# Moving the K projections earlier in the attention step and the Q splits ahead of the softmax work, across the tensor, scalar, vector and sync engines

A Trainium2 kernel in raw Bass, reviewed for correctness before it was run.

## The reference

~~~python
import numpy as np
import jax
import jax.numpy as jnp
def _softmax(x, axis=-1):
    return jax.nn.softmax(x, axis=axis)
def _gelu(x):
    return jax.nn.gelu(x, approximate=True)
def _silu(x):
    return jax.nn.silu(x)
def _sigmoid(x):
    return jax.nn.sigmoid(x)
def _layernorm(x, axis=-1, eps=1e-05):
    m = jnp.mean(x, axis=axis, keepdims=True)
    v = jnp.var(x, axis=axis, keepdims=True)
    return (x - m) / jnp.sqrt(v + eps)
def _scatter_add(tgt, idx, src, axis=0):
    return tgt.at[idx].add(src)
def _segment_sum(src, seg, n):
    return jax.ops.segment_sum(src, seg, n)
kernel_name = 'mk_xattn_ffn_d1_seqx_r4_818720'
def setup_inputs(seed: int=0):
    np.random.seed(seed)
    _w = jnp.asarray
    def _rec_inputs():
        import jax
        import jax.numpy as jnp
        _rk = jax.random.key(seed)
        x = -0.0003929 + 0.9999 * jax.random.normal(jax.random.fold_in(_rk, 1), (16, 128, 1024), jnp.float32)
        _lenS = 128 - jax.random.randint(jax.random.fold_in(_rk, 7), (16,), 0, max(1, 128 // 4) + 1, jnp.int32)
        _lenS2 = 128 - jax.random.randint(jax.random.fold_in(_rk, 8), (16,), 0, max(1, 128 // 4) + 1, jnp.int32)
        _ctx_4096P = jax.random.normal(jax.random.fold_in(_rk, 11), (16, 16, 1024), jnp.float32)
        _ctx_4096c = jax.random.dirichlet(jax.random.fold_in(_rk, 511), 0.3 * jnp.ones((16,), jnp.float32), (16, 128))
        _ctx_4096t = jnp.einsum('bsk,bkd->bsd', _ctx_4096c, _ctx_4096P)
        _ctx_4096t = _ctx_4096t * jax.lax.rsqrt(jnp.mean(jnp.square(_ctx_4096t)) + 1e-12) * 0.953939
        ctx_4096 = 2.81802e-05 + 1.00001 * (_ctx_4096t + 0.3 * jax.random.normal(jax.random.fold_in(_rk, 611), (16, 128, 1024), jnp.float32))
        _validS = jnp.arange(128)[None, :] < _lenS[:, None]
        _validS2 = jnp.arange(128)[None, :] < _lenS2[:, None]
        _causal = jnp.tril(jnp.ones((128, 128), dtype=bool))
        mask_SxS2_bk0 = jnp.logical_not(jnp.broadcast_to(_validS2[0:1, :], (128, 128)))
        return (x, ctx_4096, mask_SxS2_bk0)
    x, ctx_4096, mask_SxS2_bk0 = _rec_inputs()
    def _L0_xattn_setup():
        import jax, jax.numpy as jnp
        import numpy as np
        N_HEAD = 32
        D_MODEL = 1024
        N_KV_GROUPS = 8
        D_HEAD = D_MODEL // N_HEAD
        H_PER_G = N_HEAD // N_KV_GROUPS
        KV_DIM = N_KV_GROUPS * D_HEAD
        B, S = (2, 512)
        key = jax.random.key(seed)
        ks = jax.random.split(key, 8)
        q = jax.random.normal(ks[0], (B, S, D_MODEL), dtype=jnp.float32)
        k = jax.random.normal(ks[1], (B, S, D_MODEL), dtype=jnp.float32)
        v = jax.random.normal(ks[2], (B, S, D_MODEL), dtype=jnp.float32)
        mask = jnp.tril(jnp.ones((S, S), dtype=bool))
        w_q = jax.random.uniform(ks[3], (D_MODEL, D_MODEL), dtype=jnp.float32) * 0.02
        w_k = jax.random.uniform(ks[4], (KV_DIM, D_MODEL), dtype=jnp.float32) * 0.02
        w_v = jax.random.uniform(ks[5], (KV_DIM, D_MODEL), dtype=jnp.float32) * 0.02
        w_out = jax.random.uniform(ks[6], (D_MODEL, D_MODEL), dtype=jnp.float32) * 0.02
        return {'q': q, 'k': k, 'v': v, 'w_q': w_q, 'w_k': w_k, 'w_v': w_v, 'w_out': w_out, 'mask': mask}
    _L0_xattn_all = _L0_xattn_setup()
    _L0_xattn_in = {k: v for k, v in _L0_xattn_all.items() if k in ('w_q', 'w_k', 'w_v', 'w_out')}
    del _L0_xattn_all
    def _L0_ffn_setup():
        import jax, jax.numpy as jnp
        import numpy as np
        M = 1024
        K = 1024
        def _make_2to4_mask(key, shape):
            scores = jax.random.normal(key, shape)
            g = scores.reshape(shape[0], shape[1] // 4, 4)
            rank = jnp.argsort(jnp.argsort(-jnp.abs(g), axis=-1), axis=-1)
            return (rank < 2).reshape(shape).astype(jnp.float32)
        key = jax.random.key(seed)
        k_x, k_w12, k_b12, k_w3, k_b3, k_m = jax.random.split(key, 6)
        x = jax.random.normal(k_x, (4, 512, K), dtype=jnp.float32)
        w12_dense = jax.random.normal(k_w12, (2 * M, K), dtype=jnp.float32) * (1.0 / np.sqrt(K))
        mask12 = _make_2to4_mask(k_m, (2 * M, K))
        w12 = w12_dense * mask12
        b12 = jax.random.normal(k_b12, (2 * M,), dtype=jnp.float32) * 0.01
        w3 = jax.random.normal(k_w3, (M, M), dtype=jnp.float32) * (1.0 / np.sqrt(M))
        b3 = jax.random.normal(k_b3, (M,), dtype=jnp.float32) * 0.01
        return {'x': x, 'w12': w12, 'b12': b12, 'w3': w3, 'b3': b3}
    _L0_ffn_all = _L0_ffn_setup()
    _L0_ffn_in = {k: v for k, v in _L0_ffn_all.items() if k in ('w12', 'b12', 'w3', 'b3')}
    del _L0_ffn_all
    return {'x': x, 'ctx_4096': ctx_4096, 'mask_SxS2_bk0': mask_SxS2_bk0, 'L0_xattn_w_q': _L0_xattn_in['w_q'], 'L0_xattn_w_k': _L0_xattn_in['w_k'], 'L0_xattn_w_v': _L0_xattn_in['w_v'], 'L0_xattn_w_out': _L0_xattn_in['w_out'], 'L0_ffn_w12': _L0_ffn_in['w12'], 'L0_ffn_b12': _L0_ffn_in['b12'], 'L0_ffn_w3': _L0_ffn_in['w3'], 'L0_ffn_b3': _L0_ffn_in['b3']}
def reference(x, ctx_4096, mask_SxS2_bk0, L0_xattn_w_q, L0_xattn_w_k, L0_xattn_w_v, L0_xattn_w_out, L0_ffn_w12, L0_ffn_b12, L0_ffn_w3, L0_ffn_b3):
    import jax
    import jax.numpy as jnp
    def _L0_xattn_ref(q, k, v, w_q, w_k, w_v, w_out, mask):
        import jax, jax.numpy as jnp
        import numpy as np
        N_HEAD = 32
        D_MODEL = 1024
        N_KV_GROUPS = 8
        D_HEAD = D_MODEL // N_HEAD
        H_PER_G = N_HEAD // N_KV_GROUPS
        KV_DIM = N_KV_GROUPS * D_HEAD
        B, S = (2, 512)
        b, n, _ = q.shape
        s = k.shape[1]
        query = q @ w_q.T
        key = k @ w_k.T
        value = v @ w_v.T
        query = query.reshape(b, n, N_HEAD, D_HEAD).transpose(0, 2, 1, 3)
        query = query.reshape(b, N_KV_GROUPS, H_PER_G, n, D_HEAD)
        key = key.reshape(b, s, N_KV_GROUPS, D_HEAD).transpose(0, 2, 1, 3)
        value = value.reshape(b, s, N_KV_GROUPS, D_HEAD).transpose(0, 2, 1, 3)
        scores = jnp.einsum('bghnd,bgsd->bghns', query, key) / D_HEAD ** 0.5
        scores = jnp.where(mask, scores, jnp.finfo(scores.dtype).min)
        attention = jax.nn.softmax(scores, axis=-1)
        out = jnp.einsum('bghns,bgsd->bghnd', attention, value)
        out = out.transpose(0, 3, 1, 2, 4).reshape(b, n, D_MODEL)
        return out @ w_out.T
    def _L0_ffn_ref(x, w12, b12, w3, b3):
        import jax, jax.numpy as jnp
        import numpy as np
        M = 1024
        K = 1024
        def _make_2to4_mask(key, shape):
            scores = jax.random.normal(key, shape)
            g = scores.reshape(shape[0], shape[1] // 4, 4)
            rank = jnp.argsort(jnp.argsort(-jnp.abs(g), axis=-1), axis=-1)
            return (rank < 2).reshape(shape).astype(jnp.float32)
        x12 = jnp.einsum('bsk,mk->bsm', x, w12) + b12
        x1, x2 = jnp.split(x12, 2, axis=-1)
        x4 = jax.nn.silu(x1) * x2
        return jnp.einsum('bsm,nm->bsn', x4, w3) + b3
    x = x + _L0_xattn_ref(_layernorm(x, axis=-1), ctx_4096, ctx_4096, L0_xattn_w_q, L0_xattn_w_k, L0_xattn_w_v, L0_xattn_w_out, mask_SxS2_bk0)
    x = x + _L0_ffn_ref(_layernorm(x, axis=-1), L0_ffn_w12, L0_ffn_b12, L0_ffn_w3, L0_ffn_b3)
    return x
_drawn_inputs = setup_inputs
def setup_inputs(seed=0):
    import zlib
    import numpy as np
    out = dict(_drawn_inputs(seed))
    spreads = {}
    factors = {'L0_xattn_w_out': 2.855, 'L0_ffn_b12': 30.053, 'L0_ffn_b3': 21.992}
    for name, (base, spread) in spreads.items():
        noise = np.random.default_rng([zlib.crc32(name.encode()), seed]).standard_normal(out[name].shape)
        drawn = base * np.exp(spread * noise) if base else spread * noise
        out[name] = jnp.asarray(drawn.astype(out[name].dtype))
    for name, factor in factors.items():
        out[name] = (out[name] * factor).astype(out[name].dtype)
    return out
~~~

## The kernel before

This version passed the check below.

Parts that the change does not touch are left out, as marked.

~~~python
from contextlib import ExitStack
import concourse.bass as bass
from concourse import mybir
F32 = mybir.dt.float32
F16 = mybir.dt.float16
BF16 = mybir.dt.bfloat16
U32 = mybir.dt.uint32
U8 = mybir.dt.uint8
ALU = mybir.AluOpType
ACT = mybir.ActivationFunctionType
AX_X = mybir.AxisListType.X
RMAX = bass.bass_isa.ReduceOp.max
P = 128
D = 1024
KC = D // P
SEQ = 128
HEADS, GROUPS, DH = 32, 8, 32
HPG = HEADS // GROUPS
KV = GROUPS * DH
TOK = 16 * SEQ
U = 2
AB = U * SEQ
NB = TOK // AB
FB = 512
NF = TOK // FB
FT = FB // P
M = D
MC = M // P
HALF = 512
EPS = 1e-5
VW = DH + 2
EXPONENT = 0x7F800000
MASKED = -(2.0 ** 100)
XN_SCALE = 2.0 ** 8
W_SCALE = 2.0 ** 13
Q_FACTOR = 2.0 ** -13 * DH ** -0.5
KV_FACTOR = 2.0 ** -20
C_SCORE = 2.0 ** -14
C_OUT = 2.0 ** -19
C_HID = 2.0 ** -21
C_FFN = 2.0 ** -26
NDMA_STACK = 12
def xattn_ffn(nc, x, ctx_t, mask, wq_t, wk_t, wv_t, wo_t, w12_t, b12_t, w3_t, b3_row, out):
    x_blocks = x.rearrange("(b u p) d -> b p u d", b=NB, p=P)
    x1_dram = nc.dram_tensor("x1_scratch", (TOK, D), F32, kind="Internal").ap()
# ... lines 46 to 50 left out
    with ExitStack() as stack:
        def sb(name, shape, dt):
            return stack.enter_context(nc.sbuf_tensor(name, shape, dt))
        def sem(name):
            return stack.enter_context(nc.semaphore(name))
# ... lines 56 to 119 left out
        NW = GROUPS + 2 + 4 + MC + 4
        NSCALE = NW - (MC - 1)
        CH_Q, CH_K, CH_V, CH_O = 0, GROUPS, GROUPS + 1, GROUPS + 2
# ... lines 123 to 153 left out
        bank = [stack.enter_context(nc.psum_tensor(f"bank{i}", [P, HALF], F32)) for i in range(8)]
        B_SCORE, B_TURN, B_AV, B_ATTN_T, B_DENSE = bank[0:2], bank[2:4], bank[4], bank[5], bank[6:8]
        B_FFN = bank[4:8]
        B_XT = bank[0:4]
        s_mask, s_b12, s_b3 = sem("mask_loaded"), sem("b12_loaded"), sem("b3_loaded")
        s_wload = [sem(f"weights_loaded_{i}") for i in range(8)]
        s_wload += [sem(f"weights_loaded_{i}") if i in (11, 14, 15) else None for i in range(8, 16)]
        s_wlook, s_w12max, s_w12init = sem("w12_looked_at"), sem("w12_max_step"), sem("w12_max_init")
        s_wmax, s_wtop, s_wscale = sem("w_max_done"), sem("w_top_done"), sem("w_scale_done")
        s_whi, s_wready = sem("w_hi_done"), sem("w_ready")
        s_wscaled, s_wpool = sem("w_scaled_on_pool"), sem("w_ready_on_pool")
        s_ident, s_vinit, s_maskadd = sem("ident_done"), sem("v_init_done"), sem("mask_add_done")
        s_xfirst = sem("first_row_tile_loaded")
        s_xload, s_ctxload, s_xres = sem("x_loaded"), sem("ctx_loaded"), sem("x_res_loaded")
        s_ctxmax, s_ctxtop, s_ctxscale, s_ctx = sem("ctx_max_done"), sem("ctx_top_done"), sem("ctx_scale_done"), sem("ctx_ready")
        s_ctxhi = sem("ctx_hi_done")
        s_norm, s_stat, s_var, s_rstd = sem("norm_done"), sem("stats_done"), sem("var_done"), sem("rstd_done")
        s_xt, s_xthi, s_xn = sem("x_turned"), sem("xn_hi_done"), sem("xn_ready")
        s_dense, s_dhi, s_dread = sem("dense_done"), sem("dense_hi_done"), sem("dense_read")
        s_qst = [sem("q_stack_loaded_0"), sem("q_stack_loaded_1")]
        s_kst = sem("k_stack_loaded")
        s_score, s_sread, s_neg, s_prob = sem("score_done"), sem("score_read"), sem("neg_max_done"), sem("prob_done")
        s_pt, s_pthi, s_ptread = sem("prob_turned"), sem("prob_t_hi_done"), sem("prob_t_ready")
        s_av, s_inv, s_avread = sem("av_done"), sem("inv_sum_done"), sem("attn_ready")
        s_ot, s_othi, s_otread = sem("attn_turned"), sem("attn_t_hi_done"), sem("attn_t_ready")
        s_cout, s_x1 = sem("c_out_done"), sem("x1_stored")
        s_chain, s_alone = sem("vector_chain"), sem("waits_alone")
        s_const, s_const3 = sem("ffn_consts_done"), sem("ffn_out_consts_done")
        s_scales, s_ctxstep = sem("block_scales_done"), sem("ctx_step_done")
        s_bmax, s_btop = sem("b_max_done"), sem("b_top_done")
        s_yload, s_yres, s_yresb = sem("y_loaded"), sem("y_res_loaded"), sem("y_res_with_b3")
        s_yt, s_ythi, s_yn = sem("y_turned"), sem("yn_hi_done"), sem("yn_ready")
        s_h, s_silu, s_gated, s_hhi, s_hid = sem("h_done"), sem("silu_done"), sem("gated_done"), sem("hid_hi_done"), sem("hid_ready")
        s_y, s_yread, s_out = sem("y_done"), sem("ffn_bank_read"), sem("out_stored")
        block = stack.enter_context(nc.Block())
        def dense0(t):
            return 0 if isinstance(t, int) and t == 0 else 16 * t - 4
        Q, K, V = 0, 1, 2
        ORDER_FIRST = [(Q, m) for m in range(GROUPS)] + [(K, 0), (K, 1), (V, 0), (V, 1)]
        ORDER = [(Q, 0), (Q, 1), (Q, 2), (Q, 3), (Q, 4), (Q, 5), (K, 0), (Q, 6), (Q, 7), (K, 1), (V, 0), (V, 1)]
        K_AT, V_AT = (5, 7), (9, 10)
        def number(t, kind, i):
            return (ORDER_FIRST if isinstance(t, int) and t == 0 else ORDER).index((kind, i))
        def dense_bank(t, kind, i):
            return B_DENSE[number(t, kind, i) % 2]
        STEPS = GROUPS + 4
        CTX_SCALE_AT = 1
        ROWS_AT, ROWS_AT_END = GROUPS, 6
        def alone(engine):
            engine.sem_inc(s_alone, 1)
        chunks = []
        for m in range(GROUPS):
            chunks.append((CH_Q + m, wq_t[m], m, 1, wq[:, 0, m], wq[:, 1, m]))
        chunks.append((CH_K, wk_t, 0, 2, wk[:, 0], wk[:, 1]))
        chunks.append((CH_V, wv_t, 2, 2, wv[:, 0], wv[:, 1]))
        for k in range(4):
            quarter = [wo[:, k // 2, part, :, 256 * (k % 2):256 * (k % 2) + 256] for part in range(2)]
            chunks.append((CH_O + k, wo_t[k], 2 * (k % 2), 2, quarter[0], quarter[1]))
        for m in range(MC):
            slot = (0, 2, 8 + 3, 0, 2, 8 + 6, 8 + 7, 0)[m]
            chunks.append((CH_12 + m, w12_t[m], slot, 2 if slot < 8 else 1, w12[:, m, 0], w12[:, m, 1]))
        for k in range(4):
            quarter = [w3[:, k // 2, part, :, 256 * (k % 2):256 * (k % 2) + 256] for part in range(2)]
            chunks.append((CH_3 + k, w3_t[k], 2 * (k % 2), 2, quarter[0], quarter[1]))
        last_user, w_arrival, loads = [None] * 16, [], [0] * 16
        for n, (_, _, slot, width, _, _) in enumerate(chunks):
            free_after = [last_user[s] for s in range(slot, slot + width) if last_user[s] is not None]
            for s in range(slot, slot + width):
                last_user[s] = n
            loads[slot] += 16
            w_arrival.append((free_after, loads[slot]))
        def stage(n):
            _, _, slot, width, _, _ = chunks[n]
            if slot >= 8:
                return arena_in[:, 4096 * (slot - 8):4096 * (slot - 7)].bitcast(F32)
            if slot >= 4:
                return score[:, slot - 4, :, :].rearrange("p u n -> p (u n)")
            return wstage[:, slot * 1024:(slot + width) * 1024]
        def scale_of(n):
            return n if n <= CH_12 else CH_12 if n < CH_3 else n - (MC - 1)
        def col(n):
            return slice(scale_of(n), scale_of(n) + 1)
        W_OUT_AT = {GROUPS: CH_O + 1, GROUPS + 2: CH_O + 2, STEPS: CH_O + 3}
        W_OUT_SUM_AT = {GROUPS + 1: CH_O + 2, GROUPS + 3: CH_O + 3}
        W12_AT = {GROUPS + 1: CH_12, GROUPS + 2: CH_12 + 1, STEPS: CH_12 + 2}
        W12_ON_POOL = (CH_12 + 2, CH_12 + 4, CH_12 + 6)
        W12_AT_END = {0: CH_12 + 3, 1: CH_12 + 4, 2: CH_12 + 5, 3: CH_12 + 6, STEPS: CH_12 + 7}
        def ready(n):
            if n in W12_ON_POOL:
                return s_wpool, W12_ON_POOL.index(n) + 1
            return s_wready, sum(k not in W12_ON_POOL for k in range(n + 1))
        def split_in(t):
            if isinstance(t, int) and t == 1:
                return W_OUT_AT
            if isinstance(t, int) and t == NB - 1:
                return W12_AT
            if isinstance(t, int) and t == NB:
                return W12_AT_END
            return {}
        def rows_dst(t):
            if isinstance(t, int) and t >= NB:
                return yn[:, :, :, AB * (t - NB):AB * (t - NB) + AB]
            return xn
        @block.sync
        def _(sp):
            def load_chunk(n):
                for last in sorted(set(w_arrival[n][0])):
                    sp.wait_ge(*ready(last))
                if n == CH_12 + 2:
                    sp.wait_ge(s_dense, dense0(NB - 1) + number(NB - 1, Q, GROUPS - 1) + 1)
                if n in (CH_12 + 5, CH_12 + 6):
                    sp.wait_ge(s_dense, dense0(NB - 1) + GROUPS + 4)
                sp.dma_start(stage(n), chunks[n][1]).then_inc(s_wload[chunks[n][2]], 16)
            def load_ctx(t):
                sp.wait_ge(s_ctx, 4 * t)
                alone(sp)
                sp.dma_start(ctx_in[:, :], ctx_t[bass.ds(t, 1)].rearrange("o p n -> (o p) n")).then_inc(s_ctxload, 16)
            def stack_q(t, half):
                sp.wait_ge(s_dread, dense0(t) + number(t, Q, 4 * half + 3) + 1)
                for j in range(HPG):
                    for r, part in ((0, 0), (1, 1), (2, 0)):
                        sp.dma_start(q_stack[DH * r:DH * r + DH, 4 * half:4 * half + 4, j, :],
                                     q_part[DH * j:DH * j + DH, half, part]).then_inc(s_qst[half], 16)
            def stack_k(t):
                sp.wait_ge(s_dread, dense0(t) + number(t, K, 1) + 1)
                for g in range(4):
                    for r, part in ((0, 0), (1, 0), (2, 1)):
                        sp.dma_start(k_stack[DH * r:DH * r + DH, :, g, :],
                                     k_part[DH * g:DH * g + DH, part]).then_inc(s_kst, 16)
            def load_x(t):
                sp.wait_ge(s_xt, 4 * t)
                alone(sp)
                rows = at(x1_blocks, t - NB) if isinstance(t, int) and t >= NB else at(x_blocks, t)
                sp.dma_start(x_in, rows).then_inc(s_xload, 16)
            def store_x1(t):
                sp.wait_ge(s_dread, dense0(t + 1) if not (isinstance(t, int) and t == NB) else dense0(t) + 4)
                alone(sp)
                sp.dma_start(at(x1_blocks, t - 1), x_res).then_inc(s_x1, 16)
                if not (isinstance(t, int) and t == NB):
                    sp.wait_ge(s_x1, 16 * t)
                    alone(sp)
                    sp.dma_start(x_res, at(x_blocks, t)).then_inc(s_xres, 16)
            def iteration(t, early=(), late=(), tail=()):
                load_x(t + 1)
                for n in early:
                    load_chunk(n)
                for half in range(2):
                    sp.wait_ge(s_score, 16 * (t - 1) + 8 * half + 8)
                    alone(sp)
                    stack_q(t, half)
                    if half == 0 and not (isinstance(t, int) and t == NB - 1):
                        load_ctx(t + 1)
                for n in late:
                    load_chunk(n)
                sp.wait_ge(s_score, 16 * t)
                alone(sp)
                stack_k(t)
                for n in tail:
                    load_chunk(n)
            sp.dma_start(x_in[:, 0], x_blocks[0, :, 0]).then_inc(s_xfirst, 16)
            sp.dma_start(x_in[:, 1], x_blocks[0, :, 1]).then_inc(s_xload, 16)
            load_chunk(0)
            load_chunk(1)
            sp.dma_start(mask_u8[:, :], mask).then_inc(s_mask, 16)
# ... lines 318 to 372 left out
            sp.dma_start(b3_all, b3_row.broadcast_to([P, D])).then_inc(s_b3, 16)
            sp.wait_ge(s_dense, dense0(NB) + 4)
            sp.dma_start(y_res, at(x1_ffn, 0)).then_inc(s_yres, 16)
            ffn_block(0, True)
# ... lines 377 to 380 left out
        def _(pool):
# ... lines 382 to 384 left out
            def chunk_lo(n):
                _, _, _, _, hi, lo = chunks[n]
                i = W12_ON_POOL.index(n)
                src = stage(n)
                pool.wait_ge(s_whi, n + 1)
# ... lines 390 to 402 left out
            def split_ctx(t, k):
# ... lines 404 to 406 left out
                if k == 0:
                    pool.wait_ge(s_ctxscale, t + 1)
                    if not (isinstance(t, int) and t == 0):
                        pool.wait_ge(s_dense, dense0(t))
                pool.tensor_tensor(hi, ctx_in[:, cols], spread, ALU.mult).then_inc(s_ctxhi, 1)
                pool.wait_ge(s_ctxhi, 8 * t + 2 * k + 1)
# ... lines 413 to 475 left out
        def _(act):
            w12_free = {CH_12: number(NB - 1, Q, GROUPS - 1) + 1, CH_12 + 5: number(NB - 1, K, 1) + 1,
                        CH_12 + 6: GROUPS + 4}
            def high(n):
# ... lines 480 to 484 left out
                if n in w12_free:
                    act.wait_ge(s_dense, dense0(NB - 1) + w12_free[n])
                if n == CH_3:
                    act.wait_ge(s_dense, dense0(NB) + 4)
                act.activation(hi, stage(n).rearrange("p (c o) -> p c o", c=KC), ACT.Copy,
                               scale=w_scale[:, col(n)]).then_inc(s_whi, 1)
# ... lines 491 to 495 left out
            def turned_hi(t):
                for q in range(4):
# ... lines 498 to 502 left out
                    if q == 0 and not (isinstance(t, int) and t in (0, NB + 1)):
                        act.wait_ge(s_dense, dense0(t - 1) + number(t - 1, Q, GROUPS - 1) + 1)
                    act.activation(rows_dst(t)[:, 0, 4 * h:4 * h + 4, P * u:P * u + P],
                                   B_XT[q][:, :].rearrange("p (c n) -> p c n", c=4), ACT.Copy).then_inc(s_xthi, 1)
            def q_hi(t, m):
                if m % 4 == 0 and not (isinstance(t, int) and t == 0):
                    act.wait_ge(s_qst[m // 4], 16 * NDMA_STACK * t)
                act.wait_ge(s_dense, dense0(t) + number(t, Q, m) + 1)
                act.activation(q_part[:, m // 4, 0, m % 4], dense_bank(t, Q, m)[:, 0:AB], ACT.Copy,
                               scale=Q_FACTOR).then_inc(s_dhi, 1)
            def k_hi(t, b):
                if b == 0 and not (isinstance(t, int) and t == 0):
                    act.wait_ge(s_kst, 16 * NDMA_STACK * t)
                act.wait_ge(s_dense, dense0(t) + number(t, K, b) + 1)
                act.activation(k_part[:, 0, b], dense_bank(t, K, b)[:, 0:AB], ACT.Copy, scale=KV_FACTOR).then_inc(s_dhi, 1)
            def v_hi(t, u, attend):
                if u == 0 and attend:
                    act.wait_ge(s_av, 8 * t)
                act.wait_ge(s_dense, dense0(t) + GROUPS + 2 + u + 1)
                act.activation(v_aug[:, 0, u, :, 0:DH], B_DENSE[u][:, 0:KV].rearrange("p (g w) -> p g w", g=GROUPS),
                               ACT.Copy, scale=KV_FACTOR).then_inc(s_dhi, 1)
            def exps(a, m, u):
                act.wait_ge(s_neg, 8 * a + m + 1)
                for j in range(HPG):
                    s = score[:, m % 4, u, SEQ * j:SEQ * j + SEQ]
                    ins = act.activation(s, s, ACT.Exp, bias=neg_max[:, m % 4, HPG * u + j:HPG * u + j + 1],
                                         scale=c_score[:, m:m + 1])
                ins.then_inc(s_prob, 1)
            def prob_hi(a, m):
                for u in range(U):
                    if u == 0 and m >= 2:
                        act.wait_ge(s_av, 8 * a + m - 1)
                    act.wait_ge(s_pt, 16 * a + 2 * m + u + 1)
                    act.activation(prob_t[:, m % 2, 0, u], B_TURN[u][:, :], ACT.Copy).then_inc(s_pthi, 1)
            def attn_hi(t, m):
                a = t - 1
                act.wait_ge(s_ot, 8 * a + m + 1)
                if m == 0:
                    act.wait_ge(s_dense, dense0(t))
                act.activation(attn_t[:, 0, m], B_ATTN_T[:, 0:AB], ACT.Copy).then_inc(s_othi, 1)
            def iteration(t, project, attend):
                a = t - 1
                split = split_in(t)
                for s in range(STEPS):
                    if attend and 1 <= s <= GROUPS:
                        exps(a, s - 1, 0)
                    if attend and 2 <= s < GROUPS + 2:
                        prob_hi(a, s - 2)
                    if s in split:
                        high(split[s])
                    if attend and 4 <= s:
                        attn_hi(t, s - 4)
                    if project and 1 <= s <= GROUPS:
                        q_hi(t, s - 1)
                    if attend and 1 <= s <= GROUPS:
                        exps(a, s - 1, 1)
                    if project and s - 1 in K_AT:
                        k_hi(t, K_AT.index(s - 1))
                    if isinstance(t, int) and t == 1 and s in W_OUT_SUM_AT:
                        chunk_sum(W_OUT_SUM_AT[s])
                if project:
                    v_hi(t, 0, attend)
                    v_hi(t, 1, attend)
                turned_hi(t + 1)
                if STEPS in split:
                    high(split[STEPS])
            chunk_sum(0)
            chunk_sum(1)
            high(0)
            turned_hi(0)
            for m in range(GROUPS + 2):
                if m + 2 < CH_O:
                    chunk_sum(m + 2)
                if m + 1 < CH_O:
                    high(m + 1)
                if 1 <= m <= GROUPS:
                    q_hi(0, m - 1)
            chunk_sum(CH_O)
            k_hi(0, 0)
            high(CH_O)
            k_hi(0, 1)
            chunk_sum(CH_O + 1)
            act.wait_ge(s_vinit, 3)
            for u in range(U):
                v_hi(0, u, False)
            turned_hi(1)
            iteration(1, True, True)
            with act.Fori(2, NB - 1) as t:
                iteration(t, True, True)
            iteration(NB - 1, True, True)
            iteration(NB, False, True)
            def y_hi(f):
                for q in range(8):
# ... lines 596 to 620 left out
        def _(pe):
# ... lines 622 to 629 left out
            def dense(t, k, dst, lhs, rhs):
                if not (isinstance(t, int) and t == 0 and k < 2):
                    pe.wait_ge(s_dread, dense0(t) + k - 1)
                product(dst, lhs, rhs).then_inc(s_dense, 1)
            def q_proj(t, m):
                if isinstance(t, int) and t == 0:
                    pe.wait_ge(*ready(CH_Q + m))
                if m == 0:
                    pe.wait_ge(s_xn, 4 * t + 4)
                dense(t, number(t, Q, m), dense_bank(t, Q, m)[:, 0:AB], lambda s, c: wq[:, s, m, c], lambda s, c: xn[:, s, c])
            def k_proj(t, b):
                if b == 0:
                    pe.wait_ge(s_ctx, 4 * t + 4)
                    if isinstance(t, int) and t == 0:
                        pe.wait_ge(*ready(CH_K))
                dense(t, number(t, K, b), dense_bank(t, K, b)[:, 0:AB], lambda s, c: wk[:, s, c, P * b:P * b + P],
                      lambda s, c: ctx[:, s, c])
            def v_proj(t, u):
# ... lines 648 to 675 left out
            def weigh(t, m):
                a = t - 1
                if m == 0:
                    pe.wait_ge(s_dread, dense0(t))
                else:
                    pe.wait_ge(s_avread, 8 * a + m)
# ... lines 682 to 686 left out
                            ins = pe.matmul(dst, prob_t[:, m % 2, p, u, SEQ * j:SEQ * j + SEQ], v_aug[:, v, u, m],
                                            start=(n == 0), stop=(n == 2))
                ins.then_inc(s_av, 1)
            def turn_attn(a, m):
                pe.wait_ge(s_avread, 8 * a + m + 1)
                if m >= 1:
                    pe.wait_ge(s_otread, 8 * a + m)
                for u in range(U):
                    ins = pe.transpose(B_ATTN_T[:, P * u:P * u + P], attn[:, m % 2, P * u:P * u + P], ident[:, :])
                ins.then_inc(s_ot, 1)
            def turn_x(t, attend):
                for q in range(4):
                    u, h = q // 2, q % 2
                    if h == 0:
                        pe.wait_ge(s_norm, 2 * t + u + 1)
                    if attend and q == 0:
                        pe.wait_ge(s_sread, 16 * (t - 1))
                    if attend and q == 2:
                        pe.wait_ge(s_ptread, 16 * (t - 1))
                    for c in range(4):
                        ins = pe.transpose(B_XT[q][:, P * c:P * c + P],
                                           x_in[:, u, P * (4 * h + c):P * (4 * h + c) + P], ident[:, :])
                    ins.then_inc(s_xt, 1)
            def out_proj(t, q, k):
                a = t - 1
                h, u = q // 2, q % 2
                if q == 0:
                    pe.wait_ge(s_otread, 8 * a + 8)
                if isinstance(t, int) and t == 1 and u == 0:
                    pe.wait_ge(*ready(CH_O + 2 * h + 1))
                dense(t, k, B_DENSE[q % 2][:, :], lambda s, c: attn_t[:, s, c, P * u:P * u + P],
                      lambda s, c: wo[:, h, s, c])
            def iteration(t, project, attend):
                a = t - 1
                for s in range(STEPS):
                    if not project and s < 4:
                        out_proj(t - 1, s, 12 + s)
                    if attend and s < GROUPS:
                        scores(t, s)
                    if attend and 2 <= s < GROUPS + 2:
                        turn_prob(a, s - 2)
                    if attend and 3 <= s < GROUPS + 3:
                        weigh(t, s - 3)
                    if attend and 4 <= s:
                        turn_attn(a, s - 4)
                    if project:
                        if s < GROUPS:
                            q_proj(t, s)
                        if s in K_AT:
                            k_proj(t, K_AT.index(s))
                        if s in V_AT:
                            v_proj(t, V_AT.index(s))
                turn_x(t + 1, attend)
                if not (isinstance(t, int) and t == NB - 1):
                    for q in range(4):
                        out_proj(t, q, 12 + q if project else q)
            pe.wait_ge(s_ident, 2)
            turn_x(0, False)
            pe.wait_ge(s_vinit, 3)
            for s in range(GROUPS):
                q_proj(0, s)
            for b in range(2):
                k_proj(0, b)
            for u in range(U):
                v_proj(0, u)
            turn_x(1, False)
            iteration(1, True, True)
            with pe.Fori(2, NB - 1) as t:
                iteration(t, True, True)
            iteration(NB - 1, True, True)
            iteration(NB, False, True)
            def turn_y(f, half):
                for q in range(4 * half, 4 * half + 4):
                    u, h = q // 2, q % 2
                    if h == 0:
                        pe.wait_ge(s_norm, 2 * NB + FT * f + u + 1)
                    if q >= 4:
                        pe.wait_ge(s_yn, 8 * (f - 1) + q - 3)
                    for c in range(4):
                        ins = pe.transpose(B_XT[q % 4][:, P * c:P * c + P],
                                           y_in[:, u, P * (4 * h + c):P * (4 * h + c) + P], ident[:, :])
                    ins.then_inc(s_yt, 1)
            def ffn_block(f, prefetch):
                start = isinstance(f, int) and f == 0
                if start:
                    pe.wait_ge(s_xn, 4 * (NB + 2))
                else:
                    pe.wait_ge(s_yn, 8 * f)
                for m in range(MC):
                    if start:
# ... lines 777 to 780 left out
                        elif m == 1:
                            pe.wait_ge(s_dread, dense0(NB) + 4)
                    elif m == 0:
                        pe.wait_ge(s_yread, 8 * f - 2)
# ... lines 785 to 812 left out
        def _(dve):
# ... lines 814 to 818 left out
            def chunk_max(n):
                slot = chunks[n][2]
                dve.wait_ge(s_wload[slot], w_arrival[n][1])
                dve.tensor_reduce(w_max[:, col(n)], stage(n), AX_X, ALU.max, apply_absolute_value=True)\
                   .then_inc(s_wmax, 1)
            def chunk_scale(n):
                c = col(n)
                dve.wait_ge(s_wtop, scale_of(n) + 1)
                link(dve.tensor_scalar(w_top[:, c], w_top[:, c], 2.0 ** -100, None, ALU.max))
                link(dve.tensor_scalar(w_exp[:, c].bitcast(U32), w_top[:, c].bitcast(U32), EXPONENT, None,
                                       ALU.bitwise_and))
# ... lines 830 to 858 left out
            def low(dst, src, factor, hi, n_hi):
                dve.wait_ge(s_dhi, n_hi)
                dve.scalar_tensor_tensor(out=dst, in0=src, scalar=factor, in1=hi, op0=ALU.mult, op1=ALU.subtract)\
                   .then_inc(s_dread, 1)
            def q_lo(t, m):
                low(q_part[:, m // 4, 1, m % 4], dense_bank(t, Q, m)[:, 0:AB], Q_FACTOR,
                    q_part[:, m // 4, 0, m % 4], 12 * t + number(t, Q, m) + 1)
            def k_lo(t, b):
                low(k_part[:, 1, b], dense_bank(t, K, b)[:, 0:AB], KV_FACTOR, k_part[:, 0, b],
                    12 * t + number(t, K, b) + 1)
            def v_lo(t, u):
                low(v_aug[:, 1, u, :, 0:DH], B_DENSE[u][:, 0:KV].rearrange("p (g w) -> p g w", g=GROUPS), KV_FACTOR,
                    v_aug[:, 0, u, :, 0:DH], 12 * t + GROUPS + 2 + u + 1)
            def row_maxima(a, m):
                for u in range(U):
# ... lines 874 to 877 left out
                    for j in range(HPG):
                        ins = dve.tensor_tensor_reduce(
                            score[:, m % 4, u, SEQ * j:SEQ * j + SEQ], B_SCORE[u][:, SEQ * j:SEQ * j + SEQ],
                            mask_add[:, :], 1.0, MASKED * 2, ALU.add, ALU.max,
                            row_max[:, m % 4, HPG * u + j:HPG * u + j + 1])
                    ins.then_inc(s_sread, 1)
# ... lines 884 to 923 left out
            def residual(t, q, k):
                h, u = q // 2, q % 2
                if q == 0:
                    dve.wait_ge(s_xres, 16 * t)
                dve.wait_ge(s_dense, dense0(t) + k + 1)
                for n in range(2):
                    cols = x_res[:, u, HALF * h + 256 * n:HALF * h + 256 * n + 256]
                    ins = dve.scalar_tensor_tensor(out=cols, in0=B_DENSE[q % 2][:, 256 * n:256 * n + 256],
                                                   scalar=c_out[:, 2 * h + n:2 * h + n + 1], in1=cols,
                                                   op0=ALU.mult, op1=ALU.add)
                ins.then_inc(s_dread, 1)
            def block_scales(t):
                if isinstance(t, int) and t == NB:
                    dve.wait_ge(s_prob, 16 * (t - 1))
                else:
                    dve.wait_ge(s_dread, dense0(t))
                dve.tensor_scalar(c_score[:, :], score_base[:, :], ctx_exp[:, 0:1], None, ALU.mult)
                dve.tensor_scalar(c_neg[:, :], score_base[:, :], ctx_exp[:, 0:1], -1.0, ALU.mult, ALU.mult)
                dve.tensor_scalar(ctx_exp_kept[:, :], ctx_exp[:, :], 1.0, None, ALU.mult).then_inc(s_scales, 1)
                dve.wait_ge(s_scales, t)
            def ctx_max_of(t):
                dve.wait_ge(s_ctxload, 16 * t + 16)
                dve.tensor_reduce(ctx_max[:, :], ctx_in[:, :], AX_X, ALU.max, apply_absolute_value=True)\
                   .then_inc(s_ctxmax, 1)
            def ctx_scale_of(t):
                dve.wait_ge(s_ctxtop, t + 1)
                dve.tensor_scalar(ctx_top[:, :], ctx_top[:, :], 2.0 ** -100, None, ALU.max).then_inc(s_ctxstep, 1)
                dve.wait_ge(s_ctxstep, 3 * t + 1)
                dve.tensor_scalar(ctx_exp[:, :].bitcast(U32), ctx_top[:, :].bitcast(U32), EXPONENT, None,
                                  ALU.bitwise_and).then_inc(s_ctxstep, 1)
                dve.wait_ge(s_ctxstep, 3 * t + 2)
                dve.reciprocal(ctx_inv[:, :], ctx_exp[:, :]).then_inc(s_ctxstep, 1)
                dve.wait_ge(s_ctxstep, 3 * t + 3)
                dve.tensor_scalar(ctx_scale[:, :], ctx_inv[:, :], W_SCALE, None, ALU.mult).then_inc(s_ctxscale, 1)
            def look_at_w12(t):
                dve.wait_ge(s_wlook, 16 * (t - 1))
                dve.tensor_reduce(w12_part[:, :], wstage[:, :], AX_X, ALU.max, apply_absolute_value=True)\
                   .then_inc(s_w12max, 1)
                dve.wait_ge(s_w12max, 2 * t - 3)
                top12 = w_max[:, col(CH_12)]
                dve.tensor_tensor(top12, top12, w12_part[:, :], ALU.max).then_inc(s_w12max, 1)
            def iteration(t, project, attend):
                a = t - 1
                split = split_in(t)
                if isinstance(t, int) and t == NB - 1:
                    dve.wait_ge(s_w12max, 2 * (NB - 3))
                    dve.sem_inc(s_wmax, 1)
                if not project:
                    output_scales(t - 1)
                if attend:
                    block_scales(t)
                for s in range(STEPS):
                    if attend and s < GROUPS:
                        row_maxima(a, s)
                    if s in split and split[s] < CH_12:
                        chunk_scale(split[s])
                    if s == 0 and isinstance(t, int) and t == 1:
                        ctx_max_of(t)
                    if project and s == CTX_SCALE_AT:
                        ctx_scale_of(t)
                    if not project and s < 4:
                        residual(t - 1, s, 12 + s)
                    if attend and 2 <= s < GROUPS + 2:
                        prob_lo(a, s - 2)
                    if attend and 3 <= s < GROUPS + 3:
                        divide(a, s - 3)
                    if attend and 4 <= s:
                        attn_lo(a, s - 4)
                    if project and 1 <= s <= GROUPS:
                        q_lo(t, s - 1)
                    if project and s - 1 in K_AT:
                        k_lo(t, K_AT.index(s - 1))
                    r0 = ROWS_AT if project else ROWS_AT_END
                    if s == r0:
                        dve.wait_ge(s_xload, 16 * t + 32)
                    if s in (r0, r0 + 1):
                        row_stats(x_in[:, s - r0], 2 * t + 2 + s - r0, s - r0)
                    if s in (r0 + 1, r0 + 2):
                        normalise(x_in[:, s - r0 - 1], 2 * t + 1 + s - r0, s - r0 - 1)
                    if s in split and split[s] not in W12_ON_POOL:
                        chunk_lo(split[s])
                    if s == 5 and isinstance(t, int) and t == NB - 1:
                        chunk_scale(CH_12)
                if project:
                    v_lo(t, 0)
                    v_lo(t, 1)
                turned_lo(t + 1)
                if STEPS in split:
                    if split[STEPS] < CH_12:
                        chunk_scale(split[STEPS])
                    if split[STEPS] not in W12_ON_POOL:
                        chunk_lo(split[STEPS])
                if isinstance(t, int) and t == 1:
                    link(dve.tensor_scalar(out_base[:, :], w_exp[:, CH_O:CH_O + 4], w_exp[:, CH_V:CH_V + 1], C_OUT,
                                           ALU.mult, ALU.mult))
                if not project:
                    ffn_factors()
                if not (isinstance(t, int) and t == NB - 1):
                    output_scales(t)
                    for q in range(4):
                        residual(t, q, 12 + q if project else q)
                        if q == 0 and project:
                            ctx_max_of(t + 1)
                        if q == 1 and not isinstance(t, int):
                            look_at_w12(t)
            dve.wait_ge(s_xfirst, 16)
            row_stats(x_in[:, 0], 0, 0)
            dve.wait_ge(s_xload, 16)
            row_stats(x_in[:, 1], 1, 1)
# ... lines 1033 to 1037 left out
            for m in range(GROUPS + 2):
# ... lines 1039 to 1044 left out
                if 2 <= m < GROUPS:
                    q_lo(0, m - 2)
                if m:
                    chunk_lo(m)
                if m >= GROUPS:
                    q_lo(0, m - 2)
            dve.wait_ge(s_xload, 32)
            row_stats(x_in[:, 0], 2, 0)
# ... lines 1053 to 1071 left out
            dve.wait_ge(s_b12, 16)
            dve.tensor_reduce(bound[:, 1:2], b12[:, :], AX_X, ALU.max, apply_absolute_value=True).then_inc(s_bmax, 1)
            iteration(NB, False, True)
            def y_stats(f, u):
# ... lines 1076 to 1127 left out
_OUT = (16, 128, 1024)
def kernel(x, ctx_4096, mask_SxS2_bk0, L0_xattn_w_q, L0_xattn_w_k, L0_xattn_w_v, L0_xattn_w_out, L0_ffn_w12,
# ... lines 1130 to 1153 left out
    args = [nc.dram_tensor(name, a.shape, mybir.dt.from_np(a.dtype), kind="ExternalInput").ap()
            for name, a in arrays.items()]
    out = nc.dram_tensor("out", (TOK, D), F32, kind="ExternalOutput").ap()
# ... lines 1157 to 1160 left out
~~~

## The change

The change rebalances one pipelined iteration in which block t is projected while block t-1 is attended. The two K projections move to steps 4 and 6 and are issued right after the scores, so that the tensor engine has independent work before it needs the probabilities. The scalar and vector engines split each Q projection into its high and low halves earlier in the step, which frees the two dense PSUM banks sooner. `ORDER`, `K_AT` and the wait in `stack_k` are updated to the new numbering.

~~~diff
--- before.py
+++ after.py
@@ -189,10 +189,10 @@
         def dense0(t):
             return 0 if isinstance(t, int) and t == 0 else 16 * t - 4
         Q, K, V = 0, 1, 2
         ORDER_FIRST = [(Q, m) for m in range(GROUPS)] + [(K, 0), (K, 1), (V, 0), (V, 1)]
-        ORDER = [(Q, 0), (Q, 1), (Q, 2), (Q, 3), (Q, 4), (Q, 5), (K, 0), (Q, 6), (Q, 7), (K, 1), (V, 0), (V, 1)]
-        K_AT, V_AT = (5, 7), (9, 10)
+        ORDER = [(Q, 0), (Q, 1), (Q, 2), (Q, 3), (K, 0), (Q, 4), (Q, 5), (K, 1), (Q, 6), (Q, 7), (V, 0), (V, 1)]
+        K_AT, V_AT = (4, 6), (9,10)
         def number(t, kind, i):
             return (ORDER_FIRST if isinstance(t, int) and t == 0 else ORDER).index((kind, i))
         def dense_bank(t, kind, i):
             return B_DENSE[number(t, kind, i) % 2]
@@ -274,9 +274,9 @@
                     for r, part in ((0, 0), (1, 1), (2, 0)):
                         sp.dma_start(q_stack[DH * r:DH * r + DH, 4 * half:4 * half + 4, j, :],
                                      q_part[DH * j:DH * j + DH, half, part]).then_inc(s_qst[half], 16)
             def stack_k(t):
-                sp.wait_ge(s_dread, dense0(t) + number(t, K, 1) + 1)
+                sp.wait_ge(s_dread, dense0(t) + max(number(t, K, 1), number(t, Q, 7)) + 1)
                 for g in range(4):
                     for r, part in ((0, 0), (1, 0), (2, 1)):
                         sp.dma_start(k_stack[DH * r:DH * r + DH, :, g, :],
                                      k_part[DH * g:DH * g + DH, part]).then_inc(s_kst, 16)
@@ -545,16 +545,16 @@
                 split = split_in(t)
                 for s in range(STEPS):
                     if attend and 1 <= s <= GROUPS:
                         exps(a, s - 1, 0)
+                    if project and 1 <= s <= GROUPS:
+                        q_hi(t, s - 1)
                     if attend and 2 <= s < GROUPS + 2:
                         prob_hi(a, s - 2)
                     if s in split:
                         high(split[s])
                     if attend and 4 <= s:
                         attn_hi(t, s - 4)
-                    if project and 1 <= s <= GROUPS:
-                        q_hi(t, s - 1)
                     if attend and 1 <= s <= GROUPS:
                         exps(a, s - 1, 1)
                     if project and s - 1 in K_AT:
                         k_hi(t, K_AT.index(s - 1))
@@ -722,8 +722,10 @@
                     if not project and s < 4:
                         out_proj(t - 1, s, 12 + s)
                     if attend and s < GROUPS:
                         scores(t, s)
+                    if project and s in K_AT:
+                        k_proj(t, K_AT.index(s))
                     if attend and 2 <= s < GROUPS + 2:
                         turn_prob(a, s - 2)
                     if attend and 3 <= s < GROUPS + 3:
                         weigh(t, s - 3)
@@ -731,10 +733,8 @@
                         turn_attn(a, s - 4)
                     if project:
                         if s < GROUPS:
                             q_proj(t, s)
-                        if s in K_AT:
-                            k_proj(t, K_AT.index(s))
                         if s in V_AT:
                             v_proj(t, V_AT.index(s))
                 turn_x(t + 1, attend)
                 if not (isinstance(t, int) and t == NB - 1):
@@ -974,8 +974,10 @@
                     block_scales(t)
                 for s in range(STEPS):
                     if attend and s < GROUPS:
                         row_maxima(a, s)
+                    if project and 1 <= s <= GROUPS:
+                        q_lo(t, s - 1)
                     if s in split and split[s] < CH_12:
                         chunk_scale(split[s])
                     if s == 0 and isinstance(t, int) and t == 1:
                         ctx_max_of(t)
@@ -988,10 +990,8 @@
                     if attend and 3 <= s < GROUPS + 3:
                         divide(a, s - 3)
                     if attend and 4 <= s:
                         attn_lo(a, s - 4)
-                    if project and 1 <= s <= GROUPS:
-                        q_lo(t, s - 1)
                     if project and s - 1 in K_AT:
                         k_lo(t, K_AT.index(s - 1))
                     r0 = ROWS_AT if project else ROWS_AT_END
                     if s == r0:
~~~

## The check

The check is the build for the chip, then a run in the instruction-level simulator with its race detector on. The run must end, and the outputs must be finite and agree with the reference within bounds. The ways it can end:

A. it passes
B. a data race: two accesses to the same memory (SBUF, PSUM or DRAM) that nothing orders, a PSUM bank conflict among them
C. a semaphore race: a wait that different increments can meet, or an increment or clear that is not ordered with a wait and can change what the wait sees
D. deadlock or hang: instructions wait on each other for ever, whether the build finds the cycle, the simulator stops, or the run times out
E. NaN or inf turns up in an output or on the way
F. wrong values: finite, but they differ from the reference by more than the check allows
G. a read of memory that was never written or still holds another tile's data, or an access out of bounds
H. the build refuses the kernel: no space, an operand or instruction that the hardware rules do not allow, or a check of the builder such as low-precision accumulation
I. the chip stops the program with an error

## The review, before the run

**Dense numbering on the tensor engine.** With `K_AT = (4, 6)` and `k_proj` ahead of `q_proj`, the issue order is Q0 Q1 Q2 Q3 K0 Q4 Q5 K1 Q6 Q7 V0 V1. This equals the new `ORDER`, so K0=4, Q4=5, Q5=6, K1=7, Q6=8, Q7=9, V0=10, V1=11. Banks alternate by parity, and V0 and V1 still land on `B_DENSE[0]` and `B_DENSE[1]`.

**Dense numbering on the scalar engine.** At step 5 the code calls `q_hi(t, 4)` near the top and `k_hi(t, 0)` at the end. At step 7 it calls `q_hi(t, 6)` and then `k_hi(t, 1)`. So `s_dhi` counts Q4 fifth and K0 sixth, the reverse of `ORDER`.

The vector waits still cover this. `q_lo(t, 4)` waits for 12t+6, which needs both high halves. The later `k_lo(t, 0)` waits for 12t+5, which is already met.

**Dense banks and `s_dread`: the place of least trust.** `dense` waits with `pe.wait_ge(s_dread, dense0(t) + k - 1)`. That frees a bank only if the vector engine reads the products in `ORDER`. At step 5 the vector engine runs `q_lo(t, 4)`, then `prob_lo(a, 3)`, `divide(a, 2)`, `attn_lo(a, 1)`, and only then `k_lo(t, 0)`.

Take t=1, where `dense0` is 12.
- Reads of Q0 to Q3 bring `s_dread` to 16.
- `q_lo(1, 4)` brings it to 17, and `k_lo(1, 0)` brings it to 18.
- Q5 has k=6, so it waits for 12+6-1 = 17 and writes bank 6 % 2 = 0.
- K0 has number 4 and also sits in bank 0. Its low half has not been read when the count is 17.

Q5 may therefore start while three groups of vector work still stand before `k_lo(1, 0)`.

No other wait closes the gap. At step 5 the tensor engine runs scores 5, turn 3, weigh 2 and turn_attn 1. The vector-engine products these need come from step 4 or earlier. `k_lo` itself waits only for `s_dhi`, so it is not ordered against Q5 in either direction.

K0's high half is safe, because the fifth read already needed `s_dhi` at 12t+6. The low half is not. It would subtract K0's high part from Q5's product.

The pattern repeats at step 7. Q7 (k=9, bank 1) waits for `dense0(t) + 8`, which `q_lo(t, 6)` supplies as the eighth read. K1 (number 7, bank 1) is the ninth read. Both pairs recur in every iteration that projects.

The PSUM page of the Trainium skill says the chip does not arbitrate a tensor write and a vector read of one bank and quadrant. The two accesses have to be ordered by a semaphore.

**Deadlock.** The over-long wait in `q_lo(t, 4)` needs the end of scalar step 5. That needs turn_prob 3 and turn_attn 1 on the tensor engine, both issued before Q5 and fed by vector step 4. There is no cycle. Step 7 has the same shape. K0 at step 4 waits for `s_ctx`, whose scale comes from vector step 1.

**Stacks.**
- `stack_q(t, 0)` waits for four reads, which are Q0 to Q3.
- `stack_q(t, 1)` and `stack_k` wait for ten reads, and the first ten are all the Q and K reads in either order.
- `k_hi` and `q_hi` still wait for the earlier DMAs before overwriting the parts.

**W12 and xn reuse.** `turned_hi` and `CH_12` wait for Q7's new count of 10. `CH_12 + 5` now waits for only 8, but the scalar engine has passed `v_hi` by then, and its load waits for all 12.

**Totals.** Twelve high halves, twelve projection reads and four output reads per iteration are unchanged. The prologue keeps `ORDER_FIRST`. Shapes, dtypes and space are untouched.

**Numerics.** If the ordering fault were not reported, K's low half would be wrong by whole products, which is a value error rather than NaN.

Chances: A 3%, B 88%, C 2%, D 3%, E 0.5%, F 2.5%, G 0.5%, H 0.3%, I 0.2%.

Forecast: B

## The result

The version failed with a data race.

~~~text
PsumBankConflict: PSUM bank conflict (core 0): DVE READ(bank6) and the earlier PE WRITE(bank6) both use PSUM bank 6, partitions 0-31, and nothing orders them: the earlier instruction is PE instruction #630 and engine DVE is only synchronized with PE instructions through #620. Two engines may not access one 2048-byte PSUM bank within the same 32-partition quadrant at the same time, reads included and whether or not their bytes overlap (here partitions 0-127 on PE and 0-127 on DVE): the bank is one single-ported RAM per partition and the hardware does not arbitrate. On trn2 the NEFF runs to completion and NRT reports TRAINIUM_NC_ERROR_TYPE_PSUM_COLLISION (NRT_EXEC_COMPLETED_WITH_ERR, code 1004), a colliding read can return corrupted data and a colliding Activation or DVE write is mostly dropped; measured for every pairing of a PE write, an Activation read or write and a DVE read or write in one block, clean across quadrants and across banks. Order the two with a semaphore wait, or put them on different banks. (neuron-cc's scheduler fences such pairs, in a pass concourse does not run; Tile serializes the accesses to each PSUM bank.)
Prior Instruction I-2574 :  PE Matmult out=[dt.float32@bank6_set:[[512, 128], [1, 256]]] in=[dt.float16@arena_work_set+8960:[[32768, 128], [1, 256]], dt.float16@arena_in_set+5504:[[32768, 128], [1, 128]]] start_tensor_calc=False stop_tensor_calc=False tile_size=(128, 128) tile_position=(0, 0) 
Current Instruction I-7631 : DVE TensorScalarPtr wait:S[dense_hi_done]>=17 out=[dt.float16@k_part_set+512:[[1024, 128], [1, 256]]] in=[dt.float32@bank6_set:[[512, 128], [1, 256]], 0.00000095367431640625, dt.float16@k_part_set:[[1024, 128], [1, 256]]] op0=AluOpType.mult reverse0=False op1=AluOpType.subtract reverse1=False apply_transpose=False is_tensor_scalar_addr=False is_scalar_tensor_tensor=True is_tensor_tensor_scan=False negate_second_output=False  update:S[dense_read]++1
~~~

## The repair

A later version passed the same check. Against the failing version:

~~~diff
--- before.py
+++ after.py
@@ -540,30 +540,30 @@
                 if m == 0:
                     act.wait_ge(s_dense, dense0(t))
                 act.activation(attn_t[:, 0, m], B_ATTN_T[:, 0:AB], ACT.Copy).then_inc(s_othi, 1)
             def iteration(t, project, attend):
                 a = t - 1
                 split = split_in(t)
                 for s in range(STEPS):
                     if attend and 1 <= s <= GROUPS:
                         exps(a, s - 1, 0)
-                    if project and 1 <= s <= GROUPS:
-                        q_hi(t, s - 1)
                     if attend and 2 <= s < GROUPS + 2:
                         prob_hi(a, s - 2)
                     if s in split:
                         high(split[s])
                     if attend and 4 <= s:
                         attn_hi(t, s - 4)
+                    if project and s - 1 in K_AT:
+                        k_hi(t, K_AT.index(s - 1))
+                    if project and 1 <= s <= GROUPS:
+                        q_hi(t, s - 1)
                     if attend and 1 <= s <= GROUPS:
                         exps(a, s - 1, 1)
-                    if project and s - 1 in K_AT:
-                        k_hi(t, K_AT.index(s - 1))
                     if isinstance(t, int) and t == 1 and s in W_OUT_SUM_AT:
                         chunk_sum(W_OUT_SUM_AT[s])
                 if project:
                     v_hi(t, 0, attend)
                     v_hi(t, 1, attend)
                 turned_hi(t + 1)
                 if STEPS in split:
                     high(split[STEPS])
             chunk_sum(0)
@@ -969,36 +969,36 @@
                     dve.wait_ge(s_w12max, 2 * (NB - 3))
                     dve.sem_inc(s_wmax, 1)
                 if not project:
                     output_scales(t - 1)
                 if attend:
                     block_scales(t)
                 for s in range(STEPS):
                     if attend and s < GROUPS:
                         row_maxima(a, s)
-                    if project and 1 <= s <= GROUPS:
-                        q_lo(t, s - 1)
                     if s in split and split[s] < CH_12:
                         chunk_scale(split[s])
                     if s == 0 and isinstance(t, int) and t == 1:
                         ctx_max_of(t)
                     if project and s == CTX_SCALE_AT:
                         ctx_scale_of(t)
                     if not project and s < 4:
                         residual(t - 1, s, 12 + s)
                     if attend and 2 <= s < GROUPS + 2:
                         prob_lo(a, s - 2)
                     if attend and 3 <= s < GROUPS + 3:
                         divide(a, s - 3)
                     if attend and 4 <= s:
                         attn_lo(a, s - 4)
                     if project and s - 1 in K_AT:
                         k_lo(t, K_AT.index(s - 1))
+                    if project and 1 <= s <= GROUPS:
+                        q_lo(t, s - 1)
                     r0 = ROWS_AT if project else ROWS_AT_END
                     if s == r0:
                         dve.wait_ge(s_xload, 16 * t + 32)
                     if s in (r0, r0 + 1):
                         row_stats(x_in[:, s - r0], 2 * t + 2 + s - r0, s - r0)
                     if s in (r0 + 1, r0 + 2):
                         normalise(x_in[:, s - r0 - 1], 2 * t + 1 + s - r0, s - r0 - 1)
                     if s in split and split[s] not in W12_ON_POOL:
                         chunk_lo(split[s])
~~~

## Which parts matter

Each of these was run through the same check:

- only the part of the repair at lines 549 to 550 (from `if project and 1 <= s <= GROUPS:`) of the failing version: deadlocked ("DeadlockException: Deadlock detected! / simulate(): machine quiescent with 57 timeline(s) still parked — deadlock: /   core 0 I-127: parked on SemWait { wait: SyncWait { sync_type: semaphore, id: 149, ant_name: Some("score_done"), wait_mode: sem_ge_imm, wait_value: Some(8), wait_reg: None }, receive_overhead_ns: 0 }")
- only the part of the repair at lines 557 to 560 (from `if attend and 1 <= s <= GROUPS:`) of the failing version: failed with a data race ("RaceCondition: Single-core race (core 0) / WRITE(arena_work) without proper synchronization with prior op WRITE(arena_work) which is Activation instruction #48, but this WRITE is only synchronized with Activation instructions through #43. / Prior Instruction I-858 : ACT Activation wait:S[dense_done]>=13 out=[dt.float16@arena_work_set+12288:[[32768, 128], [1, 256]]] in=[dt.float32@bank6_set:[[512, 128], [1, 256]], 0, 0.000021579186437577746, 0] func=ActivationFunctionType.Copy  update:S[dense_hi_done]++1")
- only the part of the repair at lines 978 to 979 (from `if project and 1 <= s <= GROUPS:`) of the failing version: deadlocked ("DeadlockException: Deadlock detected! / simulate(): machine quiescent with 58 timeline(s) still parked — deadlock: /   core 0 I-127: parked on SemWait { wait: SyncWait { sync_type: semaphore, id: 149, ant_name: Some("score_done"), wait_mode: sem_ge_imm, wait_value: Some(8), wait_reg: None }, receive_overhead_ns: 0 }")
- the repair without its part at lines 549 to 550 (from `if project and 1 <= s <= GROUPS:`) of the failing version: failed with a data race ("RaceCondition: Single-core race (core 0) / WRITE(arena_work) without proper synchronization with prior op WRITE(arena_work) which is Activation instruction #48, but this WRITE is only synchronized with Activation instructions through #43. / Prior Instruction I-858 : ACT Activation wait:S[dense_done]>=13 out=[dt.float16@arena_work_set+12288:[[32768, 128], [1, 256]]] in=[dt.float32@bank6_set:[[512, 128], [1, 256]], 0, 0.000021579186437577746, 0] func=ActivationFunctionType.Copy  update:S[dense_hi_done]++1")
- the repair without its part at lines 557 to 560 (from `if attend and 1 <= s <= GROUPS:`) of the failing version: deadlocked ("DeadlockException: Deadlock detected! / simulate(): machine quiescent with 59 timeline(s) still parked — deadlock: /   core 0 I-127: parked on SemWait { wait: SyncWait { sync_type: semaphore, id: 149, ant_name: Some("score_done"), wait_mode: sem_ge_imm, wait_value: Some(8), wait_reg: None }, receive_overhead_ns: 0 }")
- the repair without its part at lines 996 to 996 (from `r0 = ROWS_AT if project else ROWS_AT_END`) of the failing version: deadlocked ("DeadlockException: Deadlock detected! / simulate(): machine quiescent with 57 timeline(s) still parked — deadlock: /   core 0 I-127: parked on SemWait { wait: SyncWait { sync_type: semaphore, id: 149, ant_name: Some("score_done"), wait_mode: sem_ge_imm, wait_value: Some(8), wait_reg: None }, receive_overhead_ns: 0 }")

## Why

**The fault.** The change put the K projection ahead of the Q projection of the same step on the tensor engine, but left the K split after the Q split of the same step on the scalar and vector engines.

- On the tensor engine `k_proj` comes before `q_proj`, so the order is Q0 Q1 Q2 Q3 K0 Q4 Q5 K1 Q6 Q7 V0 V1, as `ORDER` says. K0 is number 4 and Q5 is number 6. Both use `B_DENSE[0]`, which is bank 6.
- In step 5 the vector engine runs `q_lo(t, 4)`, `prob_lo`, `divide`, `attn_lo` and then `k_lo(t, 0)`.

`dense` frees a bank by count: `pe.wait_ge(s_dread, dense0(t) + k - 1)`. Take t=1, where `dense0` is 12. The low halves of Q0 to Q3 bring `s_dread` to 16. `q_lo(1, 4)`, which reads bank 7, makes 17. Q5 needs 12 + 6 - 1 = 17, so it may overwrite bank 6 before `k_lo(1, 0)` has read K0 there.

**The message.** The DVE instruction waits for `dense_hi_done` >= 17, uses the factor 2^-20 (`KV_FACTOR`) and writes `k_part_set+512`. Since 12·1 + 4 + 1 = 17, it is `k_lo(1, 0)`. The earlier PE write is 256 columns wide in bank 6. Its stationary offset is 5504 = 5·1024 + 3·128. That is `wq[:, 0, 5, 3]`, chunk 3 of Q5, if `wq` starts `arena_in`; the allocation is among the lines left out.

Waiting for 17 high halves does not help. The scalar engine's 17th is Q4's, and any high half of K0 or Q4 orders the reader only after those products, never before Q5.

**The repair.** At one place in the step it puts `k_hi` directly before `q_hi`, and `k_lo` directly before `q_lo`. Read 17 is then K0 and read 18 is Q4, so Q5's wait for 17 means what it should. The same holds in step 7 for K1 (number 7) and Q7 (number 9, bank 7). This is a cure: the wait is unchanged and the counted reads now come in `ORDER`.

**The part runs.** The listed parts are halves of moves, so they cannot show which engine's reordering matters.

- Removing one copy without adding the other deadlocks. In PE code `q_proj(1, 2)` at step 2 stands before `scores(t, 3)` at step 3. On the vector engine `q_lo(1, 0)` stands at step 1 in the failing order, and on the scalar engine `q_hi(1, 0)` stands at step 1. Q2 waits for `s_dread` >= 13, which only `q_lo(1, 0)` can supply so early. With `q_lo` deleted nobody supplies it. With `q_hi` deleted `q_lo(1, 0)` itself waits for a 13th high half. Later scores are never issued. The parked wait, `score_done` >= 8, equals the sync engine's first wait on `s_score` in `iteration(1)`, which follows `load_x`.
- Adding `q_hi` at the new place and keeping the old one runs it twice. The race names the write of a `q_hi` with `dense_done` >= 13, which is `q_hi(1, 0)`. The conflicting instruction is not printed; the second copy fits.

By arithmetic both engines are needed (not run). With only the scalar side repaired, `k_lo` is still the 18th read and the bank conflict stays. With only the vector side repaired, `k_lo(1, 0)` waits for 17, which Q4's high half meets before K0's is written.

**Not faults by themselves.** The repair leaves the early `k_proj`, `ORDER`, `K_AT` and the `max` in `stack_k` as they are, and it passes. Whether the Q splits had to return behind the softmax work, or could have stayed early with the K splits just before them, is not settled (not run).

## On a chip

Yes, when Q5 runs before or during `k_lo`: the Trainium skill's PSUM page says a tensor write and a vector read of one bank and quadrant at once raise an error with status 1004 and that the reads mostly return wrong data. If Q5 has already finished, the code shows that `k_lo` would subtract K0's high half from Q5's product with no error at all. Whether it happens on a given run depends on timing, which no run here measured.

## The review in hindsight

The forecast was right. The deciding step was to number the products on all three engines and ask which read brings `s_dread` to 17: "`q_lo(1, 4)` brings it to 17, and `k_lo(1, 0)` brings it to 18", while Q5 "waits for 12+6-1 = 17 and writes bank 6 % 2 = 0". The tool's instruction has the wait of `k_lo(1, 0)` and bank 6, as computed.

The review also separated the safe half from the unsafe one. The high half of K0 is read before `q_lo(1, 4)` can count, because that call waits for 12t+6; only the low half is exposed. It checked that no other wait orders `k_lo` against Q5, which rules out an accidental rescue.

No real flaw shows in the steps that the runs test. The second pair it named, K1 and Q7 in step 7, follows from the same arithmetic, but the check stopped at the first conflict and did not report it.

## What to carry to other kernels

When a counting semaphore frees buffers in rotation, a wait computed from the producer's numbering relies on the consumers finishing in that order. After moving work within a step, write out the issue order on every engine that increments or waits on the count, and compare the lists item by item. A total that still adds up does not show that the order is right: here twelve reads per block were unchanged, yet the 17th read was of the wrong bank. A reordering on the producer has to be matched on its consumers, or the waits changed to fit.
